# A change to a kernel

A Trainium2 kernel in raw Bass. Each change is traced through the code before it is run; then its result is given, and at the end why.

## The inputs

From the reference program:

~~~python
kernel_name = 'mk_adj_preln_d1_adj_r2_b2a7dd'
_drawn_inputs = setup_inputs
def setup_inputs(seed: int=0):
    np.random.seed(seed)
    _w = jnp.asarray
    def _rec_inputs():
        import jax
        import jax.numpy as jnp
        _gk = jax.random.key(seed)
        x = 7.22e-05 + 1 * jax.random.normal(jax.random.fold_in(_gk, 1), (4096, 512), jnp.float32)
        _a = jax.random.bernoulli(jax.random.fold_in(_gk, 2), 0.00195312, (4096, 4096))
        _a = jnp.logical_or(_a, jnp.swapaxes(_a, -1, -2))
        _a = jnp.logical_or(_a, jnp.eye(4096, dtype=bool))
        _af = _a.astype(jnp.float32)
        adj = _af
        return (x, adj)
    x, adj = _rec_inputs()
    def _L0_gnn_setup():
        import jax, jax.numpy as jnp
        import numpy as np
        N = 4096
        D = 512
        key = jax.random.key(seed)
        ks = jax.random.split(key, 13)
        w_scale = 1.0 / np.sqrt(D)
        inp = {'query': jax.random.normal(ks[0], (N, D), dtype=jnp.float32), 'key': jax.random.normal(ks[1], (N, D), dtype=jnp.float32), 'value': jax.random.normal(ks[2], (N, D), dtype=jnp.float32), 'adj_matrix': jax.random.randint(ks[3], (N, N), 0, 2).astype(jnp.float32), 'Wq': jax.random.normal(ks[4], (D, D), dtype=jnp.float32) * w_scale, 'bq': jax.random.normal(ks[5], (D,), dtype=jnp.float32) * 0.01, 'Wk': jax.random.normal(ks[6], (D, D), dtype=jnp.float32) * w_scale, 'bk': jax.random.normal(ks[7], (D,), dtype=jnp.float32) * 0.01, 'Wv': jax.random.normal(ks[8], (D, D), dtype=jnp.float32) * w_scale, 'bv': jax.random.normal(ks[9], (D,), dtype=jnp.float32) * 0.01, 'Wm': jax.random.normal(ks[10], (D, D), dtype=jnp.float32) * w_scale, 'bm': jax.random.normal(ks[11], (D,), dtype=jnp.float32) * 0.01}
        return inp
    _L0_gnn_all = _L0_gnn_setup()
    _L0_gnn_in = {k: v for k, v in _L0_gnn_all.items() if k in ('key', 'value', 'Wq', 'bq', 'Wk', 'bk', 'Wv', 'bv', 'Wm', 'bm')}
    del _L0_gnn_all
    return {'x': x, 'adj': adj, 'L0_gnn_key': _L0_gnn_in['key'], 'L0_gnn_value': _L0_gnn_in['value'], 'L0_gnn_Wq': _L0_gnn_in['Wq'], 'L0_gnn_bq': _L0_gnn_in['bq'], 'L0_gnn_Wk': _L0_gnn_in['Wk'], 'L0_gnn_bk': _L0_gnn_in['bk'], 'L0_gnn_Wv': _L0_gnn_in['Wv'], 'L0_gnn_bv': _L0_gnn_in['bv'], 'L0_gnn_Wm': _L0_gnn_in['Wm'], 'L0_gnn_bm': _L0_gnn_in['bm']}
def setup_inputs(seed=0):
    import zlib
    import numpy as np
    out = dict(_drawn_inputs(seed))
    spreads = {}
    factors = {'L0_gnn_bq': 64.0, 'L0_gnn_bk': 64.0, 'L0_gnn_bv': 6.089, 'L0_gnn_bm': 5.69}
    for name, (base, spread) in spreads.items():
        noise = np.random.default_rng([zlib.crc32(name.encode()), seed]).standard_normal(out[name].shape)
        drawn = base * np.exp(spread * noise) if base else spread * noise
        out[name] = jnp.asarray(drawn.astype(out[name].dtype))
    for name, factor in factors.items():
        out[name] = (out[name] * factor).astype(out[name].dtype)
    return out
~~~

## The kernel

This version passes the check below. Parts that the changes do not touch are left out, as marked.

~~~python
import concourse.bass as bass
from concourse import mybir
from contextlib import ExitStack
def adjacency_attention(nc, x, adj, key, value, Wq, bq, Wk, bk, Wv, bv, Wm, bm, out):
    fp32 = mybir.dt.float32
    fp16 = mybir.dt.float16
    bf16 = mybir.dt.bfloat16
    i32 = mybir.dt.int32
    ALU = mybir.AluOpType
    ACT = mybir.ActivationFunctionType
    X = mybir.AxisListType.X
    P = 128
    N, D = x.shape
    M = key.shape[0]
    ND = D // P
    CW = 512
    GW = 2 * CW
    G = M // GW
    PAIRS = 4
    BLK = 2 * PAIRS
# ... lines 21 to 26 left out
    OPS = 7
    HALF = D // 2
    EPS = 1e-5
    ROOT = float(N) ** 0.5
    TOP = 8192.0
    TOPQ = 4096.0
    PSCALE = 16384.0
# ... lines 34 to 36 left out
    ORDER = [1, 2, 5, 6, 3, 7, 4]
    Q_OP = {1: 0, 2: 1, 3: 6, 4: 2, 5: 3, 6: 4, 7: 5}
    K_OP = {1: 0, 2: 1, 3: 2, 4: 6, 5: 3, 6: 4, 7: 5}
# ... lines 40 to 42 left out
    with ctx:
        def sb(name, shape, dt=fp32):
            return ctx.enter_context(nc.sbuf_tensor(name, shape, dt))
        def sem(name):
            return ctx.enter_context(nc.semaphore(name))
        Kb = sb("Kb", [P, OPS, 4, 2, 2, P], fp16)
# ... lines 49 to 53 left out
        A_sb = sb("A_sb", [P, 2, ND, D], fp16)
        B_sb = sb("B_sb", [P, 2, ND, D], fp16)
        adjb = sb("adjb", [P, 2, GW])
        pT = sb("pT", [P, 4, 2, 4, P], fp16)
# ... lines 58 to 60 left out
        obias = sb("obias", [P, D])
        wrow = sb("wrow", [P, D])
        xq = sb("xq", [P, 2, D])
        xr = sb("xr", [P, D])
        row = sb("row", [P, 2, D], fp16)
# ... lines 66 to 73 stand in the diff
        wmax = sb("wmax", [P, 4])
        gmax = sb("gmax", [1, 8])
        ast, bst = sb("ast", [P, 8]), sb("bst", [P, 8])
        kst, vst = sb("kst", [P, 8]), sb("vst", [P, 8])
        kq = sb("kq", [P, 2])
# ... lines 79 to 85 left out
        cvec = sb("cvec", [P, BLK, 3])
        qst = sb("qst", [P, BLK, 5])
# ... lines 88 to 94 stand in the diff
        kd = nc.dram_tensor("k_pieces", (G, OPS, P, 4 * CW), fp16, kind="Internal").ap()
        vd = nc.dram_tensor("v_chunks", (G * VC, P, 2 * D), fp16, kind="Internal").ap()
# ... lines 97 to 99 left out
        O = [bank("O0"), bank("O1")]
        Mb = [bank("M0"), bank("M1")]
# ... lines 102 to 108 stand in the diff
        vflat = Vb[:, :, :, :].rearrange("p v h d -> p (v h d)").bitcast(fp32)
        Wm_sb = vflat[:, 0:2048].rearrange("p (k d) -> p k d", k=ND)
        Wv_sb = vflat[:, 2048:4096].rearrange("p (k d) -> p k d", k=ND)
        WmT = pT[:, :, :, :, :].rearrange("p s h m n -> p (s h m n)").bitcast(fp32).rearrange("p (k d) -> p k d", k=ND)
# ... lines 113 to 119 stand in the diff
        zt = [Zb[:, t, :, :].rearrange("p i n -> p (i n)") for t in range(2)]
# ... lines 121 to 134 stand in the diff
        def add_job(where, it, job):
# ... lines 136 to 188 left out
        for it in range(LAST):
# ... lines 190 to 194 left out
        A_PREP = {k: a for a, (w, k) in enumerate(AUX) if w == "prep"}
# ... lines 196 to 198 left out
        m_in, wv_in, bm_in, b_in = sem("m_in"), sem("wv_in"), sem("bm_in"), sem("b_in")
        kt_in = [sem(f"kt_in{g}") for g in range(8)]
        vt_in = [sem(f"vt_in{g}") for g in range(8)]
# ... lines 202 to 215 left out
        kt_mm, kt_hi, kt_lo, comb0 = sem("kt_mm"), sem("kt_hi"), sem("kt_lo"), sem("comb0")
        ident_ready, reps_ready = sem("ident_ready"), sem("reps_ready")
        start_mm, start_hi, start_act, start_dve = sem("start_mm"), sem("start_hi"), sem("start_act"), sem("start_dve")
        w_rows = sem("w_rows")
        ksq_a, ksq_d, vsq_a, vsq_d = sem("ksq_a"), sem("ksq_d"), sem("vsq_a"), sem("vsq_d")
        part_max, gm_flat, gm_max, gm_root, gm_all = (sem("part_max"), sem("gm_flat"), sem("gm_max"),
                                                      sem("gm_root"), sem("gm_all"))
        a_small, b_small, k_small, v_small = sem("a_small"), sem("b_small"), sem("k_small"), sem("v_small")
# ... lines 224 to 236 left out
        def wait(eng, s, v):
            if v > 0:
                eng.wait_ge(s, v)
# ... lines 240 to 253 left out
        def _(sp):
# ... lines 255 to 281 left out
            def job_send(n, h):
                job = JOBS[n]
                lo, hi = (0, 3) if h == 0 else (3, 7)
# ... lines 285 to 292 stand in the diff
                o = K_OP[p]
# ... lines 294 to 296 left out
                sp.dma_start(Kb[:, o, :, :, :, :].rearrange("p s h c n -> p (s h c n)"), kd[1, o, :, :]).then_inc(k_in[o], 16)
# ... lines 298 to 317 left out
            def store(k):
                wait(sp, res, k + 1)
                wait(sp, stored[k % 2], 16 * (k // 2))
# ... lines 321 to 333 stand in the diff
            wqv, wkv = [w.rearrange("(p k) d -> p k d", k=ND) for w in (Wq, Wk)]
# ... lines 335 to 345 left out
            job_send(0, 0)
# ... lines 347 to 360 stand in the diff
                if it >= 2:
# ... lines 362 to 367 left out
                    job_send(EARLY[it - 1], 1)
# ... lines 369 to 376 stand in the diff
                    x2_load(out_block(it - 3, 1))
# ... lines 378 to 413 left out
# ... lines 414 to 430 stand in the diff
        def _(pool):
            pool.memset(mhalf[:, :], -0.5)
# ... lines 433 to 439 stand in the diff
            pool.wait_ge(ident_ready, 1)
            pool.affine_select(out=ident[:, :], in_=ident[:, :], compare_op=ALU.not_equal, fill=1.0,
# ... lines 442 to 560 left out
        def _(pe):
# ... lines 562 to 565 left out
            def project(a, weights):
                wait(pe, ho_in, 16 * (a + 1))
                if a >= 2:
                    what, k = AUX[a - 2]
                    if what == "prep":
                        pe.wait_ge(m_free, k + 1)
                    else:
                        pe.wait_ge(res, k + 1)
                if a >= BLK and what == "prep":
                    pe.wait_ge(kx_lo, NR * sum(len(jobs) for it, jobs in KJ_AT.items() if it < k - BLK + 5))
                for f in range(ND):
                    last = split_product(Mb[a % 2][:, :], [ho[:, a % 2, h, f, :] for h in range(2)],
                                         [weights[:, h, f, :] for h in range(2)], f == 0, f == ND - 1)
                last.then_inc(proj, 1)
            def flat_max(c0, cols, n):
                pe.wait_ge(part_max, n)
                for c in range(cols):
                    last = nc.tensor.matmul(XB[0:1, c * P:(c + 1) * P], c0[:, c:c + 1], ident[:, :], start=True, stop=True)
# ... lines 584 to 590 stand in the diff
                    last = nc.tensor.matmul(A_BANKS[s][:, :], Wq_sb[:, k, s * P:(s + 1) * P], Wk_sb[:, k, :],
                                            start=(k == 0), stop=(k == ND - 1))
                    if k == ND - 1:
                        last.then_inc(start_mm, 1)
# ... lines 595 to 610 left out
# ... lines 611 to 625 stand in the diff
                left = HALF if o in (1, 2) else 0
                if o >= 3:
# ... lines 628 to 669 stand in the diff
# ... lines 670 to 690 left out
            def product(n, p):
                o, phase = K_OP[p], n // PAIRS
                if n % PAIRS == 0:
                    if phase == 0:
                        pe.wait_ge(kt_lo, 2 * (ORDER.index(p) + 1))
                    else:
                        pe.wait_ge(k_in[o], 16 * phase)
# ... lines 698 to 703 stand in the diff
                elif p == 2:
# ... lines 705 to 719 left out
                last.then_inc(prod, 1)
            def values(n, c):
                i, j = c // VC, c % VC
# ... lines 723 to 728 stand in the diff
# ... lines 729 to 733 left out
# ... lines 734 to 747 stand in the diff
                        product(n, p)
                    for _ in range(AFTER[at]):
                        if is_unit(v):
                            values(v, c)
# ... lines 752 to 760 stand in the diff
                    if at == 3 and it > 1:
                        for k in THROUGH_AT.get(it, []):
                            project(A_PREP[k], A_sb)
                    if at == 5 and out_block(it - 3, 1) is not None:
                        project(A_OUT[out_block(it - 3, 1)], B_sb)
# ... lines 766 to 780 stand in the diff
        def _(act):
# ... lines 782 to 788 left out
            for g in range(8):
# ... lines 790 to 795 stand in the diff
# ... lines 796 to 803 left out
            def square_k(g):
                act.wait_ge(kt_in[g], 16)
                wait(act, ksq_a, K_BY_ACT.index(g))
                nc.scalar.activation(a_scrap, K_TILE[g], ACT.Square, accum_out=ksum[:, g:g + 1]).then_inc(ksq_a, 1)
# ... lines 808 to 816 stand in the diff
                job = JOBS[n]
                x0, x1 = job_rows(n)
                act.wait_ge(q_scaled, 2 * job[1] + 2)
                wait(act, j_out[0], 16 * n)
                if n >= PAIRS:
                    act.wait_ge(kj_out, 16 * NK)
                nc.scalar.activation(qh[:, 0:2, 0, :], x0.rearrange("p (o d) -> p o d", o=2), ACT.Copy).then_inc(j_hi, 1)
                nc.scalar.activation(qh[:, 2, 0, :], x1[:, HALF:D], ACT.Copy).then_inc(j_hi, 1)
                wait(act, j_out[1], 16 * n)
                act.wait_ge(comb, 4 * n + 4)
                nc.scalar.activation(qh[:, 3:7, 0, :], cs[:, :, :], ACT.Copy).then_inc(j_hi, 1)
            def key_high(at):
# ... lines 829 to 835 stand in the diff
# ... lines 836 to 839 left out
                nc.scalar.activation(kstage[:, o0:o1, 0, :, :].rearrange("p o c n -> p o (c n)"),
                                     kx_bank(m, k)[:, 0:(o1 - o0) * HALF].rearrange("p (o d) -> p o d", o=o1 - o0),
                                     ACT.Copy, scale=kst[:, 4:5]).then_inc(kx_hi, 1)
# ... lines 843 to 849 stand in the diff
            square_k(1)
            act.wait_ge(start_mm, 1)
            nc.scalar.activation(wrow[:, :], O[1][:, :], ACT.Copy, scale=1.0 / (ROOT * HS))
            nc.scalar.activation(cst[:, :], Mb[1][:, 0:1], ACT.Copy, scale=1.0 / ROOT).then_inc(w_rows, 1)
            square_k(2)
            act.wait_ge(a_small, 5)
            for s in range(ND):
# ... lines 857 to 862 stand in the diff
            square_k(3)
            square_k(4)
            relu(3)
# ... lines 866 to 875 stand in the diff
                    wait(act, masked, 2 * (n - 1) + i + 1)
                    b = n // SPAN * BLK + 2 * (n % PAIRS) + i
                    act.dma_start(adjb[:, i, :], adj[b * P:(b + 1) * P, group(n) * GW:(group(n) + 1) * GW])\
                        .then_inc(adj_in[i], 16)
            kv = key.rearrange("(g t s p) d -> g s p t d", t=2, s=4, p=P)
            def kin_load(m):
                if m >= NK:
                    return
                g, t = KJOBS[m]
                if m > 2:
                    act.wait_ge(kx_mm, NR * (m - 1 if m > 3 else 0) + 2)
                    act.wait_ge(kc, 4 * (m if m > 3 else 1))
                elif m > 0:
                    act.wait_ge(v0_lo, 2)
                act.wait_ge(ksq_d, 2)
                act.dma_start(kin_of(m), kv[g, t, :, :, :]).then_inc(kin_in[m % 3], 16)
# ... lines 892 to 916 left out
            def snapshot(n, p, i, at):
# ... lines 918 to 922 left out
                nc.scalar.activation(Zb[:, n % 2, i, at * CW:(at + 1) * CW], BANK_OF[p][:, :], ACT.Copy).then_inc(snap, 1)
            def exponent(n, i):
                if not is_unit(n):
                    return
# ... lines 927 to 941 stand in the diff
                                     scale=PSCALE).then_inc(p_hi, 1)
# ... lines 943 to 965 left out
            for it in range(LAST):
# ... lines 967 to 977 left out
# ... lines 978 to 991 stand in the diff
# ... lines 992 to 1004 left out
                if it in V_CONV:
# ... lines 1006 to 1017 stand in the diff
                rounds_high(it, 4)
                if is_unit(n):
# ... lines 1020 to 1039 stand in the diff
                    relu(k)
# ... lines 1041 to 1049 left out
                if it == 3:
                    kin_load(4)
# ... lines 1052 to 1068 stand in the diff
                    kin_load(1)
                    kin_load(2)
        @block.vector
        def _(dve):
            def ln_stats(k):
                s = k % 2
                dve.wait_ge(x_in[s], 16 * (k // 2 + 1))
                nc.vector.bn_stats(bn[:, s, :], xq[:, s, :]).then_inc(bn_ready, 1)
                dve.wait_ge(bn_ready, k + 1)
                nc.vector.bn_aggr(mv[:, s, :], bn[:, s, :]).then_inc(stats_ready, 1)
# ... lines 1079 to 1083 left out
            def dot(k):
                dve.wait_ge(h_lo, k + 1)
                dve.wait_ge(w_rows, 1)
                wait(dve, u_chain, 2 * (k - BLK) + 2)
                nc.vector.tensor_tensor_reduce(out=xq[:, k % 2, :], in0=xq[:, k % 2, :], in1=wrow[:, :], scale=1.0,
                                               scalar=cst[:, 0:1], op0=ALU.mult, op1=ALU.add,
                                               accum_out=cvec[:, k % BLK, 2:3]).then_inc(dotted, 1)
# ... lines 1091 to 1110 left out
            def units(k):
                kk, u16 = k % BLK, k % (2 * BLK)
                dve.wait_ge(q_chain, 4 * k + 3)
                nc.vector.tensor_scalar(unit[:, u16:u16 + 1], qst[:, kk, 2:3], kq[:, 0:1], None, ALU.mult)
                nc.vector.tensor_scalar(per[:, u16:u16 + 1], qst[:, kk, 3:4], kq[:, 1:2], None, ALU.mult).then_inc(u_chain, 1)
                dve.wait_ge(dotted, k + 1)
                dve.wait_ge(u_chain, 2 * k + 1)
                nc.vector.tensor_scalar(rs[:, u16, :], cvec[:, kk, :], per[:, u16:u16 + 1], None, ALU.mult).then_inc(u_chain, 1)
            def scale_of(st, chain, src, least, top, unit_of):
                nc.vector.tensor_scalar_max(st[:, 0:1], src, least).then_inc(chain, 1)
                dve.wait_ge(chain, 1)
                nc.vector.tensor_scalar(st[:, 2:3].bitcast(i32), st[:, 0:1].bitcast(i32), EXPONENT, None,
                                        ALU.bitwise_and).then_inc(chain, 1)
                dve.wait_ge(chain, 2)
                nc.vector.reciprocal(st[:, 3:4], st[:, 2:3]).then_inc(chain, 1)
                nc.vector.tensor_scalar(st[:, 5:6], st[:, 2:3], unit_of, None, ALU.mult).then_inc(chain, 1)
                dve.wait_ge(chain, 4)
                nc.vector.tensor_scalar(st[:, 4:5], st[:, 3:4], top, None, ALU.mult).then_inc(chain, 1)
                nc.vector.tensor_scalar(st[:, 6:7], st[:, 3:4], 1.0 / unit_of, None, ALU.mult).then_inc(chain, 1)
            def largest(at, weights):
                for m, w in enumerate(weights):
                    last = nc.vector.tensor_reduce(wmax[:, at + m:at + m + 1], w.rearrange("p k d -> p (k d)"), X,
                                                   ALU.max, apply_absolute_value=True)
                last.then_inc(part_max, 1)
            def widest(c, n, cols):
                dve.wait_ge(gm_flat, n)
                return nc.vector.tensor_reduce(gmax[0:1, c:c + cols], XB[0:1, 0:cols * P].rearrange("p (c n) -> p c n", c=cols), X, ALU.max)
# ... lines 1138 to 1165 left out
            for s in range(ND):
                dve.wait_ge(start_hi, s + 1)
                nc.vector.scalar_tensor_tensor(out=A_sb[:, 1, s, :], in0=A_BANKS[s][:, :], scalar=ast[:, 4:5], in1=A_sb[:, 0, s, :],
# ... lines 1169 to 1181 stand in the diff
            def round_low(m, k):
                dve.wait_ge(kx_hi, NR * m + k + 1)
                o0, o1 = ROUNDS[k]
                nc.vector.scalar_tensor_tensor(out=kstage[:, o0:o1, 1, :, :].rearrange("p o c n -> p o (c n)"),
# ... lines 1186 to 1188 left out
                                               op0=ALU.mult, op1=ALU.subtract).then_inc(kx_lo, 1)
            def rounds_low(it, *ats):
                for at in ats:
                    for m, k in rounds_at(it, at):
# ... lines 1193 to 1199 stand in the diff
                    m = 2 * at + c
# ... lines 1201 to 1236 stand in the diff
                dve.wait_ge(gmw, 2)
# ... lines 1238 to 1247 stand in the diff
                nc.vector.tensor_reduce(vst[:, 0:1], vsum[:, :], X, ALU.max).then_inc(part_max, 1)
                widest(6, 4, 1).then_inc(gm_max, 1)
                dve.wait_ge(gm_all, 4)
# ... lines 1251 to 1279 left out
            def largest_of(n, i):
# ... lines 1281 to 1285 left out
                nc.vector.tensor_tensor_reduce(out=z, in0=drop[:, :], in1=z, scale=1.0,
# ... lines 1287 to 1293 stand in the diff
                    return
                kk, g = blk8(n, i), group(n)
# ... lines 1296 to 1335 left out
            for it in range(LAST):
# ... lines 1337 to 1350 left out
                small(u, 1)
# ... lines 1352 to 1359 stand in the diff
                    units(3)
# ... lines 1361 to 1388 left out
                if is_unit(n):
# ... lines 1390 to 1399 stand in the diff
# ... lines 1400 to 1404 left out
                if it == 0:
                    evict_q(4)
# ... lines 1407 to 1420 stand in the diff
                if it == 1:
                    evict_q(6)
# ... lines 1423 to 1431 stand in the diff
                        nc.vector.scalar_tensor_tensor(out=Vb[:, 4 * t:4 * t + 4, 1, :], in0=V_TILE[6 + t].rearrange("p (j d) -> p j d", j=4),
                                                       scalar=vst[:, 4:5], in1=Vb[:, 4 * t:4 * t + 4, 0, :],
                                                       op0=ALU.mult, op1=ALU.subtract).then_inc(v0_lo, 1)
# ... lines 1435 to 1448 left out
    for i, (shape, dtype) in enumerate(_OUTS):
# ... lines 1450 to 1454 left out
~~~

## The check

Each version is built for the chip and then run in the instruction-level simulator with its race detector on. The run must end, and the outputs must be finite and agree with the reference within bounds. A version can fail by a data race, a semaphore race, a deadlock, NaN or inf, wrong values, a read of memory that it has not written, or a refusal by the build. The simulator fills memory that was never written with NaN and refuses most reads of bytes that still belong to an earlier tile.

## Change 1, to the kernel above

~~~diff
--- before.py
+++ after.py
@@ -66,8 +66,8 @@
         ho = sb("ho", [P, 2, 2, ND, P], fp16)
         cs = sb("cs", [P, 4, HALF])
         qh = sb("qh", [P, OPS, 2, HALF], fp16)
-        kin = sb("kin", [P, 2, D])
-        vin = sb("vin", [P, 2, D])
+        kv4 = sb("kv4", [P, 4, D])
+        ones = sb("ones", [1, P])
         ident = sb("ident", [P, P])
         bqc, bkc, bvc = sb("bqc", [P, ND]), sb("bkc", [P, ND]), sb("bvc", [P, ND])
         ksum, vsum = sb("ksum", [P, 8]), sb("vsum", [P, 8])
@@ -88,7 +88,7 @@
         unit = sb("unit", [P, 2 * BLK])
         per = sb("per", [P, 2 * BLK])
         rs = sb("rs", [P, 2 * BLK, 3])
-        mrun, nb = sb("mrun", [P, BLK, G]), sb("nb", [P, BLK, G])
+        mrun, nb = sb("mrun", [P, BLK, G]), sb("nb", [P, 2])
         ps, corr = sb("ps", [P, BLK, G]), sb("corr", [P, BLK, G])
         lsum = sb("lsum", [P, BLK, G])
         rcp = sb("rcp", [P, 2, 2])
@@ -102,7 +102,7 @@
         XB = bank("XB")
         BANK_OF = {1: Sb, 6: Sb, 7: Sb, 2: Sc, 4: Sc, 5: Se, 3: Se}
         A_BANKS = [Sb, Sc, Se, O[0]]
-        ones = vin[0:1, 0, 0:P]
+        kin, vin = kv4[:, 0:2, :], kv4[:, 2:4, :]
         oflat = Oacc[:, :, :].rearrange("p b d -> p (b d)")
         Wq_sb = oflat[:, 0:2048].rearrange("p (k d) -> p k d", k=ND)
         Wk_sb = oflat[:, 2048:4096].rearrange("p (k d) -> p k d", k=ND)
@@ -113,7 +113,8 @@
         reps = ph[:, :, :, :, :].rearrange("p s t h d -> p (s t h d)").bitcast(fp32)
         def rep(i):
             return reps[:, i * ND * P:(i + 1) * ND * P].rearrange("p (k n) -> p k n", k=ND)
-        bqrep, bkrep, bvrep = rep(0), rep(1), rep(2)
+        bqrep, bkrep = rep(0), rep(1)
+        bvrep = xr[:, :].rearrange("p (k n) -> p k n", k=ND)
         kflat = Kb[:, :, :, :, :, :].rearrange("p o s h c n -> p (o s h c n)").bitcast(fp32)
         qflat = qrow[:, :, :].rearrange("p b d -> p (b d)")
         qTflat = qT[:, :, :, :, :, :].rearrange("p r o h c n -> p (r o h c n)").bitcast(fp32)
@@ -121,14 +122,12 @@
         K_TILE = [zt[0], zt[1], qflat[:, 0:2048], qflat[:, 2048:4096],
                   kflat[:, 0:2048], kflat[:, 2048:4096], kflat[:, 4096:6144], qTflat[:, 0:2048]]
         V_ORDER = [2, 3, 4, 5, 6, 7, 0, 1]
-        v_slots = [oflat[:, 0:2048], oflat[:, 2048:4096], pT[:, :, :, :, :].rearrange("p s h m n -> p (s h m n)").bitcast(fp32)]
-        V_TILE = [v_slots[s] for s in (0, 1, 2, 0, 1, 0, 1, 0)]
-        V_AFTER = [None, None, None, 0, 1, 3, 4, 5]
-        V_BY_ACT, V_BY_DVE = [2, 0, 4, 6, 7], [1, 3, 5]
+        V_TILE = [adjb[:, :, :].rearrange("p i n -> p (i n)"), reps, kv4[:, :, :].rearrange("p t d -> p (t d)"),
+                  qTflat[:, 3072:5120], qTflat[:, 5120:7168], kflat[:, 5120:7168], oflat[:, 0:2048], oflat[:, 2048:4096]]
+        V_BY_ACT, V_BY_DVE = [0, 5, 3, 6, 7], [1, 2, 4]
         K0C = oflat.rearrange("p (t s d) -> p t s d", t=4, s=4)
-        KT_BANKS = [O[0], O[1], XB]
+        KT_BANKS = [O[1], XB]
         a_scrap = drop[:, :].bitcast(bf16)
-        d_scrap = kin[:, :, :].rearrange("p t d -> p (t d)").bitcast(bf16)
         vout = xr[:, :].bitcast(fp16).rearrange("p (h d) -> p h d", h=2)
         JOBS = [("Q", 0), ("Q", 1)]
         EARLY, END = {}, {}
@@ -285,8 +284,11 @@
                 wait(sp, j_lo_p, 3 * n + 2 + h)
                 n0 = (job[1] // PAIRS - 1) * SPAN + 12 + job[1] % PAIRS
                 wait(sp, prod, OPS * (n0 + 1))
-                if job[1] < 2:
+                if n < 2:
                     sp.wait_ge(ksq_d, 2)
+                if 0 < n < PAIRS:
+                    sp.wait_ge(vsq_a, 3)
+                    sp.wait_ge(vsq_d, 3)
                 sp.dma_start_transpose(qT[:, job[1] % PAIRS, lo:hi, :, :, :].rearrange("p o h c n -> p (o h c) n"),
                                        qh[:, lo:hi, :, :].rearrange("p o h d -> p (o h d)")).then_inc(j_out[h], 16)
             def k_load(n, p):
@@ -321,13 +323,7 @@
                 sp.dma_start(out[k * P:(k + 1) * P, :], Oacc[:, k % BLK, :]).then_inc(stored[k % 2], 16)
             vt = value.rearrange("(g j p) d -> g p j d", p=P, j=4)
             def v_tile(n):
-                m = V_AFTER[n]
-                if m in V_BY_ACT:
-                    sp.wait_ge(vsq_a, V_BY_ACT.index(m) + 1)
-                elif m in V_BY_DVE:
-                    sp.wait_ge(vsq_d, V_BY_DVE.index(m) + 1)
-                elif n < 2:
-                    sp.wait_ge(kt_mm, 2 * OPS)
+                sp.wait_ge(kt_mm, 2 * OPS)
                 sp.dma_start(V_TILE[n].rearrange("p (j d) -> p j d", j=4), vt[V_ORDER[n], :, :, :]).then_inc(vt_in[n], 16)
             x_load(0)
             x_load(1)
@@ -347,14 +343,12 @@
             job_send(0, 1)
             prep_T(4)
             prep_T(5)
-            v_tile(2)
-            v_tile(0)
-            v_tile(1)
             job_send(1, 0)
             job_send(1, 1)
             x_load(6)
             x_load(7)
-            v_tile(3)
+            v_tile(6)
+            v_tile(7)
             for it in range(LAST):
                 n, u, v = it, it - 1, it - 2
                 p_T(it - 2, 1, 1)
@@ -369,8 +363,6 @@
                 if it - 1 in END:
                     job_send(END[it - 1], 0)
                     job_send(END[it - 1], 1)
-                if it == 1:
-                    v_tile(6)
                 if out_block(it - 4, 1) is not None:
                     store(out_block(it - 4, 1))
                 if out_block(it - 3, 1) is not None:
@@ -414,17 +406,13 @@
                 if v % PAIRS == PAIRS - 1 and v >= 0:
                     for j in range(4, VC - 1):
                         v_load(VC * (v // PAIRS + 1) + j)
-                if it == 1:
-                    v_tile(7)
                 if n == PAIRS - 1:
                     k_load(n, 4)
                 if v % PAIRS == PAIRS - 1 and v >= 0:
                     v_load(VC * (v // PAIRS + 1) + VC - 1)
                 if it == 0:
-                    v_tile(4)
                     for k in IN_AT[0]:
                         prep_T(k)
-                    v_tile(5)
             for s in range(2):
                 sp.wait_ge(stored[s], 16 * (NB // 2))
         @block.gpsimd
@@ -433,7 +421,7 @@
             pool.memset(half[:, :], 0.5)
             pool.memset(hscale[:, :], HS)
             pool.memset(eps[:, :], EPS)
-            pool.memset(ones, 1.0)
+            pool.memset(ones[:, :], 1.0)
             pool.memset(cvec[:, :, 0:1], 1e-5)
             pool.memset(cvec[:, :, 1:2], -1e9)
             pool.memset(ident[:, :], 0.0).then_inc(ident_ready, 1)
@@ -584,7 +572,7 @@
                 last.then_inc(gm_flat, 1)
             def spread_max(c, s, n):
                 pe.wait_ge(s, n)
-                nc.tensor.matmul(XB[:, 300:301], ones, gmax[0:1, c:c + 1], start=True, stop=True).then_inc(gm_all, 1)
+                nc.tensor.matmul(XB[:, 300:301], ones[0:1, :], gmax[0:1, c:c + 1], start=True, stop=True).then_inc(gm_all, 1)
             def a_chunk(k):
                 pe.wait_ge(w_in[k], 32)
                 for s in range(ND):
@@ -611,15 +599,6 @@
             for k in range(ND):
                 last = nc.tensor.matmul(XB[:, :], bqrep[:, k, :], Wk_sb[:, k, :], start=(k == 0), stop=(k == ND - 1))
             last.then_inc(start_mm, 1)
-            pe.wait_ge(start_dve, ND)
-            project(0, A_sb)
-            pe.wait_ge(w_rows, 1)
-            project(1, A_sb)
-            project(2, A_sb)
-            pe.wait_ge(w_rows, 2)
-            flat_max(kst[:, 0:1], 1, 2)
-            spread_max(5, gm_root, 1)
-            project(3, A_sb)
             def key_transposes(at):
                 o = K_OP[ORDER[at]]
                 rows = zt[1 if o == 2 else 0].rearrange("p (s d) -> p s d", s=4)
@@ -628,42 +607,35 @@
                     pe.wait_ge(comb0, {3: 1, 4: 2, 5: 3, 6: 4}[o])
                 for c in range(2):
                     m = 2 * at + c
-                    wait(pe, kt_lo, m - 2)
+                    wait(pe, kt_lo, m - 1)
                     if m == 0:
-                        pe.wait_ge(start_dve, ND)
+                        pe.wait_ge(w_rows, 1)
                     if m == 1:
-                        pe.wait_ge(w_rows, 1)
-                    if m == 2:
                         pe.wait_ge(k_small, 1)
+                        pe.wait_ge(b_small, 1)
                     for s in range(4):
                         src = rows[:, s, left + c * P:left + (c + 1) * P] if o < 3 else K0C[:, o - 3, s, c * P:(c + 1) * P]
-                        last = nc.tensor.transpose(KT_BANKS[m % 3][:, s * P:(s + 1) * P], src, ident[:, :])
+                        last = nc.tensor.transpose(KT_BANKS[m % 2][:, s * P:(s + 1) * P], src, ident[:, :])
                     last.then_inc(kt_mm, 1)
             wmv = Wm_sb.rearrange("f s (e k) -> f s k e", k=ND)
             def weight_transposes():
                 pe.wait_ge(m_in, 16)
-                pe.wait_ge(kt_lo, 2 * OPS)
                 for k in range(ND):
-                    if k >= 2:
-                        pe.wait_ge(start_act, k - 1)
                     for s in range(ND):
-                        last = nc.tensor.transpose(O[k % 2][:, s * P:(s + 1) * P], wmv[:, s, k, :], ident[:, :])
+                        last = nc.tensor.transpose(A_BANKS[k][:, s * P:(s + 1) * P], wmv[:, s, k, :], ident[:, :])
                     last.then_inc(start_mm, 1)
             def b_product(s):
                 if s == 0:
                     pe.wait_ge(wv_in, 16)
-                if s < 2:
-                    pe.wait_ge(start_act, ND)
-                else:
-                    pe.wait_ge(start_dve, ND + s - 1)
+                pe.wait_ge(start_act, ND)
                 for k in range(ND):
-                    last = nc.tensor.matmul(O[s % 2][:, :], Wv_sb[:, k, s * P:(s + 1) * P], WmT[:, k, :],
+                    last = nc.tensor.matmul(A_BANKS[s][:, :], Wv_sb[:, k, s * P:(s + 1) * P], WmT[:, k, :],
                                             start=(k == 0), stop=(k == ND - 1))
                 last.then_inc(start_mm, 1)
             def out_bias():
-                pe.wait_ge(b_small, 1)
+                pe.wait_ge(start_dve, 2 * ND)
                 for k in range(ND):
-                    last = nc.tensor.matmul(XB[:, :], bvrep[:, k, :], WmT[:, k, :], start=(k == 0), stop=(k == ND - 1))
+                    last = nc.tensor.matmul(O[0][:, :], bvrep[:, k, :], WmT[:, k, :], start=(k == 0), stop=(k == ND - 1))
                 last.then_inc(start_mm, 1)
             def key_round(m, k):
                 rows = kin_of(m)
@@ -698,6 +670,8 @@
                 if group(n) == 0:
                     j = JOB_AT[("Q", n // SPAN * PAIRS + n % PAIRS)]
                     pe.wait_ge(j_out[0 if Q_OP[p] < 3 else 1], 16 * (j + 1))
+                if n == 0 and p == 1:
+                    pe.wait_ge(start_dve, 2 * ND)
                 if p == 1:
                     wait(pe, cadd, 4 * (n - 1) + 3)
                     wait(pe, snap, 4 * (n - 1) + 4)
@@ -723,6 +697,8 @@
                 phase = n // PAIRS
                 if j % 4 == 0:
                     pe.wait_ge(pT_in[2 * i + j // 4], 16 * (n + 1))
+                if n == 0 and c == 0:
+                    pe.wait_ge(start_dve, 2 * ND + 1)
                 if j == 0:
                     wait(pe, oacc, 2 * (n - 1) + i + 1)
                 if i == 0 and n % PAIRS == 0:
@@ -734,14 +710,29 @@
                 last = split_product(O[i][:, :], [pT[:, 2 * i + j // 4, h, j % 4, :] for h in range(2)],
                                      [Vb[:, (phase * VC + j) % VS, h, :] for h in range(2)], j == 0, j == VC - 1)
                 last.then_inc(pv, 1)
+            pe.wait_ge(start_dve, ND)
+            project(0, A_sb)
+            pe.wait_ge(w_rows, 1)
+            project(1, A_sb)
+            project(2, A_sb)
+            weight_transposes()
+            pe.wait_ge(w_rows, 2)
+            flat_max(kst[:, 0:1], 1, 2)
+            spread_max(5, gm_root, 1)
+            project(3, A_sb)
+            b_product(0)
+            b_product(1)
+            flat_max(wmax[:, 2:4], 2, 3)
+            spread_max(3, gm_max, 3)
+            b_product(2)
+            b_product(3)
+            key_transposes(0)
+            key_transposes(1)
             for it in range(LAST):
                 n, v = it, it - 2
                 c = 0
                 for at, p in enumerate(ORDER):
                     if it == 0:
-                        if at == 0:
-                            key_transposes(0)
-                            key_transposes(1)
                         if at + 2 < OPS:
                             key_transposes(at + 2)
                     if is_unit(n):
@@ -752,9 +743,7 @@
                         c += 1
                     for m, k in rounds_at(it, at):
                         key_round(m, k)
-                    if at == 1 and it == 1:
-                        b_product(2)
-                        b_product(3)
+                    if at == 3 and it == 0:
                         out_bias()
                     if at == 2 and out_block(it - 3, 0) is not None:
                         project(A_OUT[out_block(it - 3, 0)], B_sb)
@@ -766,15 +755,9 @@
                 if it == 0:
                     project(A_PREP[4], A_sb)
                     project(A_PREP[5], A_sb)
-                    weight_transposes()
-                    flat_max(wmax[:, 2:4], 2, 3)
-                    spread_max(3, gm_max, 3)
-                    b_product(0)
-                    b_product(1)
                 if it == 1:
                     project(A_PREP[6], A_sb)
                     project(A_PREP[7], A_sb)
-                    pe.wait_ge(start_dve, ND + ND + 1)
                     flat_max(vst[:, 0:1], 1, 4)
                     spread_max(7, gm_root, 2)
         @block.scalar
@@ -790,6 +773,13 @@
                 act.dma_start(K_TILE[g].rearrange("p (j d) -> p j d", j=4), kt[g, :, :, :]).then_inc(kt_in[g], 16)
             act.dma_start(Wm_sb, Wm.rearrange("(k p) d -> p k d", p=P)).then_inc(m_in, 16)
             act.dma_start(Wv_sb, Wv.rearrange("(p k) d -> p k d", k=ND)).then_inc(wv_in, 16)
+            vt = value.rearrange("(g j p) d -> g p j d", p=P, j=4)
+            def v_tile(n):
+                act.dma_start(V_TILE[n].rearrange("p (j d) -> p j d", j=4), vt[V_ORDER[n], :, :, :]).then_inc(vt_in[n], 16)
+            v_tile(0)
+            v_tile(2)
+            v_tile(3)
+            v_tile(4)
             def relu(k):
                 wait(act, xn_ready, k + 1)
                 wait(act, ho_in, 16 * A_PREP[k])
@@ -808,9 +798,9 @@
             def square_v(n):
                 act.wait_ge(vt_in[n], 16)
                 act.wait_ge(ksq_a, len(K_BY_ACT))
-                wait(act, vsq_a, V_BY_ACT.index(n) if n == 7 else 0)
                 if n >= 6:
                     act.wait_ge(p_lo, 2)
+                    wait(act, vsq_a, V_BY_ACT.index(n))
                 scrap = V_TILE[n] if n < 6 else zt[0]
                 nc.scalar.activation(scrap, V_TILE[n], ACT.Square, accum_out=vsum[:, n:n + 1]).then_inc(vsq_a, 1)
             def job_high(n):
@@ -829,7 +819,9 @@
                 for c in range(2):
                     m = 2 * at + c
                     act.wait_ge(kt_mm, m + 1)
-                    nc.scalar.activation(Kb[:, K_OP[ORDER[at]], :, 0, c, :], KT_BANKS[m % 3][:, :].rearrange("p (s n) -> p s n", s=4),
+                    if K_OP[ORDER[at]] >= 5:
+                        act.wait_ge(vsq_a, V_BY_ACT.index(5) + 1)
+                    nc.scalar.activation(Kb[:, K_OP[ORDER[at]], :, 0, c, :], KT_BANKS[m % 2][:, :].rearrange("p (s n) -> p s n", s=4),
                                          ACT.Copy, scale=kst[:, 4:5]).then_inc(kt_hi, 1)
             def round_high(m, k):
                 act.wait_ge(kx_mm, NR * m + k + 1)
@@ -843,7 +835,7 @@
             def b_high(s):
                 act.wait_ge(start_mm, 11 + s)
                 act.wait_ge(b_small, 5)
-                nc.scalar.activation(B_sb[:, 0, s, :], O[s % 2][:, :], ACT.Copy, scale=bst[:, 4:5]).then_inc(start_hi, 1)
+                nc.scalar.activation(B_sb[:, 0, s, :], A_BANKS[s][:, :], ACT.Copy, scale=bst[:, 4:5]).then_inc(start_hi, 1)
             relu(0)
             square_k(0)
             relu(1)
@@ -857,6 +849,7 @@
                 act.wait_ge(start_mm, 2 + s)
                 nc.scalar.activation(A_sb[:, 0, s, :], A_BANKS[s][:, :], ACT.Copy, scale=ast[:, 4:5]).then_inc(start_hi, 1)
             act.wait_ge(start_mm, 6)
+            v_tile(1)
             act.wait_ge(a_small, 6)
             nc.scalar.activation(qbias[:, :], XB[:, :], ACT.Copy, scale=ast[:, 6:7]).then_inc(w_rows, 1)
             relu(2)
@@ -866,10 +859,18 @@
             q_scale(0)
             q_scale(1)
             square_k(6)
+            act.wait_ge(ksq_a, len(K_BY_ACT))
+            v_tile(5)
+            job_high(0)
+            for k in range(ND):
+                act.wait_ge(start_mm, 7 + k)
+                nc.scalar.activation(WmT[:, k, :], A_BANKS[k][:, :], ACT.Copy).then_inc(start_act, 1)
             act.wait_ge(k_small, 5)
+            square_v(0)
+            for k in range(ND):
+                b_high(k)
             key_high(0)
             key_high(1)
-            job_high(0)
             key_high(2)
             def adj_load(n, i):
                 if is_unit(n):
@@ -927,15 +928,17 @@
                 kk, g, u16 = blk8(n, i), group(n), blk16(n, i)
                 act.wait_ge(nbd, 2 * n + i + 1)
                 if g > 0:
-                    nc.scalar.activation(corr[:, kk, g:g + 1], mrun[:, kk, g - 1:g], ACT.Exp, bias=nb[:, kk, g:g + 1],
+                    nc.scalar.activation(corr[:, kk, g:g + 1], mrun[:, kk, g - 1:g], ACT.Exp, bias=nb[:, i:i + 1],
                                          scale=unit[:, u16:u16 + 1])
                 z = Zb[:, n % 2, i, :]
-                nc.scalar.activation(z, z, ACT.Exp, bias=nb[:, kk, g:g + 1], scale=unit[:, u16:u16 + 1],
+                nc.scalar.activation(z, z, ACT.Exp, bias=nb[:, i:i + 1], scale=unit[:, u16:u16 + 1],
                                      accum_out=ps[:, kk, g:g + 1]).then_inc(expd, 1)
             def p_high(n, i):
                 if not is_unit(n):
                     return
                 act.wait_ge(expd, 2 * n + i + 1)
+                if n == 0:
+                    act.wait_ge(vsq_d, 1)
                 for t in range(2):
                     wait(act, pT_in[2 * i + t], 16 * n)
                 nc.scalar.activation(ph[:, i, :, 0, :], Zb[:, n % 2, i, :].rearrange("p (t d) -> p t d", t=2), ACT.Copy,
@@ -978,14 +981,15 @@
                 rounds_high(it, 0)
                 absolute(u, 1)
                 if it == 0:
+                    act.wait_ge(vsq_a, 1)
                     adj_load(0, 0)
                     adj_load(0, 1)
-                    kin_load(0)
                 else:
                     adj_load(n, 1)
                 if it == 0:
                     key_high(3)
                     key_high(4)
+                    square_v(5)
                 if it in V_CONV:
                     value_high(V_CONV[it][0])
                 rounds_high(it, 1)
@@ -1006,12 +1010,16 @@
                     v_store(V_CONV[it][0])
                 if it == 0:
                     key_high(6)
+                    square_v(3)
                     relu(4)
                     q_scale(2)
                     q_scale(3)
                     relu(5)
                     job_high(1)
                 p_high(u, 1)
+                if it == 1:
+                    square_v(6)
+                    square_v(7)
                 rounds_high(it, 3)
                 if it in EARLY:
                     job_high(EARLY[it])
@@ -1020,20 +1028,11 @@
                     snapshot(n, 7, 1, 0)
                     k_load(n, 3)
                     k_load(n, 7)
-                if it == 0:
-                    square_v(2)
-                    square_v(0)
                 absolute(n, 0)
                 adj_load(n + 1, 0)
                 if it > 1 and it + 1 in V_CONV:
                     vin_load(V_CONV[it + 1][0])
                 rounds_high(it, 5)
-                if it == 0:
-                    for k in range(ND):
-                        act.wait_ge(start_mm, 7 + k)
-                        act.wait_ge(vsq_a, 1)
-                        nc.scalar.activation(WmT[:, k, :], O[k % 2][:, :], ACT.Copy).then_inc(start_act, 1)
-                    square_v(4)
                 for k in THROUGH_AT.get(it, []):
                     q_scale(k)
                 for k in IN_AT.get(it, []):
@@ -1052,17 +1051,12 @@
                 if it in KJ_AT:
                     k_send(KJ_AT[it][-1])
                 if it == 0:
-                    b_high(0)
-                    b_high(1)
-                if it == 1:
-                    square_v(6)
-                    square_v(7)
-                    b_high(2)
-                    b_high(3)
-                    act.wait_ge(v_small, 5)
+                    act.wait_ge(vsq_d, 2)
+                    kin_load(0)
                     vin_load(V_CONV[2][0])
                     vin_load(V_CONV[2][1])
-                    act.wait_ge(start_mm, 15)
+                if it == 1:
+                    act.wait_ge(v_small, 5)
                     for t in range(2):
                         nc.scalar.activation(Vb[:, 4 * t:4 * t + 4, 0, :], V_TILE[6 + t].rearrange("p (j d) -> p j d", j=4),
                                              ACT.Copy, scale=vst[:, 4:5]).then_inc(v0_hi, 1)
@@ -1169,13 +1163,11 @@
                                                op0=ALU.mult, op1=ALU.subtract).then_inc(start_dve, 1)
             def square_k(g):
                 dve.wait_ge(kt_in[g], 16)
-                wait(dve, ksq_d, (g - 5) // 2)
                 rows = K_TILE[g]
-                nc.vector.tensor_tensor_reduce(out=d_scrap, in0=rows, in1=rows, scale=1.0, scalar=0.0, op0=ALU.mult,
+                nc.vector.tensor_tensor_reduce(out=rows, in0=rows, in1=rows, scale=1.0, scalar=0.0, op0=ALU.mult,
                                                op1=ALU.add, accum_out=ksum[:, g:g + 1]).then_inc(ksq_d, 1)
             def square_v(n):
                 dve.wait_ge(vt_in[n], 16)
-                dve.wait_ge(ksq_d, 2)
                 rows = V_TILE[n]
                 nc.vector.tensor_tensor_reduce(out=rows, in0=rows, in1=rows, scale=1.0, scalar=0.0, op0=ALU.mult,
                                                op1=ALU.add, accum_out=vsum[:, n:n + 1]).then_inc(vsq_d, 1)
@@ -1193,7 +1185,7 @@
                         round_low(m, k)
             def b_low(s):
                 dve.wait_ge(start_hi, ND + s + 1)
-                nc.vector.scalar_tensor_tensor(out=B_sb[:, 1, s, :], in0=O[s % 2][:, :], scalar=bst[:, 4:5], in1=B_sb[:, 0, s, :],
+                nc.vector.scalar_tensor_tensor(out=B_sb[:, 1, s, :], in0=A_BANKS[s][:, :], scalar=bst[:, 4:5], in1=B_sb[:, 0, s, :],
                                                op0=ALU.mult, op1=ALU.subtract).then_inc(start_dve, 1)
             def key_low(at):
                 for c in range(2):
@@ -1201,36 +1193,9 @@
                     o = K_OP[ORDER[at]]
                     dve.wait_ge(kt_hi, m + 1)
                     nc.vector.scalar_tensor_tensor(out=Kb[:, o, :, 1, c, :],
-                                                   in0=KT_BANKS[m % 3][:, :].rearrange("p (s n) -> p s n", s=4),
+                                                   in0=KT_BANKS[m % 2][:, :].rearrange("p (s n) -> p s n", s=4),
                                                    scalar=kst[:, 4:5], in1=Kb[:, o, :, 0, c, :],
                                                    op0=ALU.mult, op1=ALU.subtract).then_inc(kt_lo, 1)
-            square_k(5)
-            evict_q(0)
-            dot(2)
-            evict_q(1)
-            dot(3)
-            square_k(7)
-            dve.wait_ge(ksq_a, 6)
-            dve.wait_ge(ksq_d, 2)
-            nc.vector.tensor_reduce(kst[:, 0:1], ksum[:, :], X, ALU.max).then_inc(part_max, 1)
-            widest(4, 2, 1).then_inc(gm_max, 1)
-            dve.wait_ge(gm_all, 2)
-            scale_of(kst, k_small, XB[:, 300:301], 2.0 ** -40, TOPQ, 1.0 / (TOPQ * TOPQ * ROOT))
-            dve.wait_ge(k_small, 6)
-            nc.vector.tensor_tensor(kq[:, 0:1], kst[:, 5:6], ast[:, 5:6], ALU.mult)
-            nc.vector.tensor_tensor(kq[:, 1:2], kst[:, 6:7], ast[:, 6:7], ALU.mult).then_inc(k_small, 1)
-            key_low(0)
-            key_low(1)
-            dve.wait_ge(k_small, 7)
-            units(0)
-            units(1)
-            key_low(2)
-            ln_stats(4)
-            ln_stats(5)
-            def largest_b():
-                dve.wait_ge(m_in, 16)
-                dve.wait_ge(wv_in, 16)
-                largest(2, (Wm_sb, Wv_sb))
             def scale_b():
                 dve.wait_ge(gm_max, 2)
                 widest(0, 3, 2).then_inc(gmw, 1)
@@ -1238,10 +1203,41 @@
                 nc.vector.tensor_tensor(gmax[0:1, 3:4], gmax[0:1, 0:1], gmax[0:1, 1:2], ALU.mult).then_inc(gm_max, 1)
                 dve.wait_ge(gm_all, 3)
                 scale_of(bst, b_small, XB[:, 300:301], 2.0 ** -40, 2 * TOP / D, D / (2 * TOP))
+            square_k(5)
+            evict_q(0)
+            dot(2)
+            evict_q(1)
+            dot(3)
+            square_k(7)
+            dve.wait_ge(m_in, 16)
+            nc.vector.tensor_reduce(wmax[:, 2:3], Wm_sb.rearrange("p k d -> p (k d)"), X, ALU.max, apply_absolute_value=True)
+            dve.wait_ge(ksq_a, 6)
+            dve.wait_ge(ksq_d, 2)
+            nc.vector.tensor_reduce(kst[:, 0:1], ksum[:, :], X, ALU.max).then_inc(part_max, 1)
+            widest(4, 2, 1).then_inc(gm_max, 1)
+            dve.wait_ge(gm_all, 2)
+            scale_of(kst, k_small, XB[:, 300:301], 2.0 ** -40, TOPQ, 1.0 / (TOPQ * TOPQ * ROOT))
+            dve.wait_ge(wv_in, 16)
+            nc.vector.tensor_reduce(wmax[:, 3:4], Wv_sb.rearrange("p k d -> p (k d)"), X, ALU.max,
+                                    apply_absolute_value=True).then_inc(part_max, 1)
+            dve.wait_ge(k_small, 6)
+            nc.vector.tensor_tensor(kq[:, 0:1], kst[:, 5:6], ast[:, 5:6], ALU.mult)
+            nc.vector.tensor_tensor(kq[:, 1:2], kst[:, 6:7], ast[:, 6:7], ALU.mult).then_inc(k_small, 1)
+            dve.wait_ge(k_small, 7)
+            units(0)
+            units(1)
+            scale_b()
+            for k in range(ND):
+                b_low(k)
+            key_low(0)
+            key_low(1)
+            key_low(2)
+            ln_stats(4)
+            ln_stats(5)
             def bias_out():
                 dve.wait_ge(start_mm, 15)
                 dve.wait_ge(bm_in, 16)
-                nc.vector.tensor_tensor(obias[:, :], XB[:, :], obias[:, :], ALU.add).then_inc(start_dve, 1)
+                nc.vector.tensor_tensor(obias[:, :], O[0][:, :], obias[:, :], ALU.add).then_inc(start_dve, 1)
             def value_scale():
                 dve.wait_ge(vsq_a, len(V_BY_ACT))
                 dve.wait_ge(vsq_d, len(V_BY_DVE))
@@ -1287,7 +1283,7 @@
                                                scalar=mrun[:, kk, g - 1:g] if g > 0 else -3.4e38,
                                                op0=ALU.add, op1=ALU.max, accum_out=mrun[:, kk, g:g + 1]).then_inc(maxd, 1)
                 dve.wait_ge(maxd, 2 * n + i + 1)
-                nc.vector.tensor_scalar(nb[:, kk, g:g + 1], mrun[:, kk, g:g + 1], unit[:, u16:u16 + 1], -1.0, ALU.mult, ALU.mult)\
+                nc.vector.tensor_scalar(nb[:, i:i + 1], mrun[:, kk, g:g + 1], unit[:, u16:u16 + 1], -1.0, ALU.mult, ALU.mult)\
                     .then_inc(nbd, 1)
             def row_sum(n, i):
                 if not is_unit(n):
@@ -1352,8 +1348,10 @@
                 largest_of(u, 1)
                 row_sum(u, 0)
                 if it == 0:
+                    square_v(1)
                     key_low(3)
                     key_low(4)
+                    square_v(2)
                     evict_q(2)
                     units(2)
                     evict_q(3)
@@ -1390,10 +1388,8 @@
                     add_up(n, 7, 1, 1, 4 * n + 4)
                 rounds_low(it, 5)
                 if it == 0:
-                    square_v(1)
-                    largest_b()
-                if it == 1:
-                    square_v(5)
+                    square_v(4)
+                    bias_out()
                 small(n, 0)
                 if is_unit(n):
                     add_up(n, 4, 1, 0, 4 * n + 4)
@@ -1407,14 +1403,10 @@
                     units(4)
                     evict_q(5)
                     units(5)
-                    scale_b()
                     ln_stats(6)
                     ln_stats(7)
                     normalise(6)
                     normalise(7)
-                    square_v(3)
-                    b_low(0)
-                    b_low(1)
                     dot(6)
                     dot(7)
                 rounds_low(it, 6)
@@ -1423,9 +1415,6 @@
                     units(6)
                     evict_q(7)
                     units(7)
-                    b_low(2)
-                    b_low(3)
-                    bias_out()
                     value_scale()
                     for t in range(2):
                         dve.wait_ge(v0_hi, t + 1)
~~~

### Trace

Step 1. Hunks in order.
- `kin`/`vin` become views of `kv4` [P,4,D]; `ones` becomes a [1,P] tensor; `nb` shrinks to [P,2].
- `bvrep` moves to `xr`. `V_TILE` now lies in `adjb`, `reps`, `kv4`, `qTflat`, `kflat` and `oflat`. `KT_BANKS` becomes [O[1], XB]; `d_scrap` goes.
- SP: `job_send` gains `vsq_*` waits; `v_tile` waits only for `kt_mm` 14 and serves tiles 6 and 7.
- PE: weight transposes, B products and key transposes 0 and 1 move before the loop and use `A_BANKS`; `out_bias` moves to O[0].
- ACT: issues tiles 0, 2, 3, 4, 1, 5; squares, WmT copies and `b_high` move; new waits before `adj_load`, `p_high`, `key_high` and `kin_load(0)`.
- DVE: in-place `square_k`; the scale_b, b_low, bias_out and square_v calls move.

Step 2. Space. `kv4` takes the 8192 bytes of the old pair, `ones` adds 512 and `nb` drops from 8*G*4 = 128 bytes (M = 4096 gives G = 4) to 8. Growth in declared sizes is 392 bytes per partition. The total cannot be formed from the printed lines.

Step 3. Sizes. `reps` must hold 2048 fp32: ph carries s, t, h of 2 and d of 512, so 4096 fp16, which fits. `qT` is 4*7*2*2*128 = 14336 fp16 = 7168 fp32, so tile 4 ends exactly at its end. `Kb` is 7*4*2*2*128 fp16 = 7168 fp32, so tile 5 (5120:7168) is exactly ops 5 and 6.

Step 4. Tile 5 against K_TILE[6] (4096:6144). `act.wait_ge(ksq_a, len(K_BY_ACT))` comes just before `v_tile(5)`, after `square_k(6)`. Can `key_high` overwrite tile 5 before its square? ORDER gives op 5 at at=5 and op 6 at at=6; both wait for `vsq_a` 2. ACT squares 0, 5, 3, 6, 7, so 2 means tile 5, and `square_v(5)` is issued before those calls.

Step 5. qT. Slot stride is 1792 fp32. Slot 1 is 1792 to 3583 and overlaps tile 3 (3072:5120); slots 2 and 3 overlap tiles 3 and 4. Jobs 1 to 3 wait for `vsq_a` 3 (0, 5, 3) and `vsq_d` 3 (1, 2, 4). Slot 0 meets only K_TILE[7], covered by `ksq_d` 2.
Does SP, held at `job_send(1, 0)`, block DVE before `square_v(4)`? Behind it SP has x_load(6), x_load(7), tiles 6 and 7 and the loop. DVE calls `ln_stats(6)` after `square_v(4)`, and prep_T(4), prep_T(5) precede the block. Unit 0 needs only job 0. No cycle appears.

Step 6. Other value tiles. Tile 0 in `adjb`: `act.wait_ge(vsq_a, 1)` stands before `adj_load(0, 0)`, with `square_v(0)` already issued. Tile 1 in `reps`: loaded after `start_mm` 6, when the PE has read bqrep and bkrep; `p_high` of unit 0 waits for `vsq_d` 1. Tile 2 in `kv4`: `kin_load(0)` and the vin loads follow `vsq_d` 2, which is tile 2. Tiles 6 and 7 cover K0C and wait for all 14 `kt_mm`.

Step 7. Semaphore numbers. `start_mm`: 1, A 2 to 5, bias row 6, weight transposes 7 to 10, B 11 to 14, out_bias 15; the consumers wait for 7+k, 11+s and 15. `part_max`: A 1, keys 2, the Wv reduction 3 (the Wm reduction is earlier on the same in-order engine), values 4. The `gm_max` and `gm_all` order A, K, B, V is kept.

Step 8. Bank XB. Can `flat_max(wmax[:, 2:4], 2, 3)` write into XB before the key scale is read from column 300? `part_max` 3 is raised after `scale_of(kst, ...)`, which itself waits on `k_small`, so the read is finished. Key transpose m=1 into XB waits for `k_small` 1 and `b_small` 1. The removed wait for `start_dve` 9 before the value maximum held XB until `bias_out` had read it, and `bias_out` now reads O[0]; `part_max` 4 is raised in `value_scale`, after `key_low(6)`.

Step 9. A_BANKS and O[0]. `start_dve` 4 frees them for the weight transposes; `start_act` 4 is required before any B product. Product (0,1) waits for `start_dve` 8, covering Sb, Sc and Se. `out_bias` takes O[0] after 8, and `values(0, 0)` waits for 9, raised by `bias_out`. O[1] opens with `w_rows` 1.

Step 10. Two key banks with `wait(pe, kt_lo, m - 1)`. m=2 needs 1, m=9 needs 8, m=13 needs 12. The old wait for m=13 was 11, already inside `key_low(5)`; m=9 needed 7, inside `key_low(3)`. The calls that must have run are the same, so no new cycle arises there.

Step 11. Start-up cycle check. PE: weight transposes, key maximum (part_max 2), spread, project(3), b_product(0) needing `start_act` 4. ACT: square_k(6), job_high(0), WmT copies, then k_small 5, square_v(0), b_high. DVE: K scale, Wv maximum, units, scale_b, b_low. `job_high(0)` waits for `comb` 4, whose producer is left out; of its printed inputs, q_scale(0) and evict_q(0) precede it. DVE's `gm_all` 3 needs B products 0 and 1 only. The chain goes forward.

Step 12. WmT sits in `pT`. Product (0,3) follows `out_bias` on the PE, and the probabilities of unit 0 depend on that product, so the first p transposes come after the WmT reads. `Vb` over Wv_sb: the removed wait for `start_mm` 15 is replaced by `b_high(3)` having waited for 14. `bvrep` in `xr`: vout comes at it >= 2, after `out_bias` at it=0; the lines that write vout are left out.

Step 13. `nb` reuse. DVE writes column i for unit n+1 while ACT may still read it for n? `row_sum(u, 0)` is called before the next `largest_of(n, 0)`, and it consumes `ps`, which the exponent writes last; its wait is in left-out lines, as is the call for i=1. No printed line shows a reversal.

Step 14. `square_v(6)` at it=1 writes zt[0] after `p_lo` 2, with p_high(0,1) already issued; tile 7 waits for `vsq_a` 4. In-place `square_k` spoils tiles 5 and 7, but the group 0 transposes read only zt[0], zt[1] and K0C.

Step 15. No printed line gives a fault. The riskiest new access is the job 1 transpose into qT over tile 3, closed by `sp.wait_ge(vsq_a, 3)`; next is the `nb` reuse, whose closing wait is unseen. The forecast is a pass, with residual risk in the hidden Pool order, the `nb` ordering and the space total.

Verdict before the run: it passes the check (chance of passing: 75 in 100).

### Result

The version passed the check.

## Why change 1 passed

A near version failed with a data race:

~~~text
RaceCondition: Single-core race (core 0)
WRITE(kv4) without proper synchronization with prior op WRITE(kv4) that updates vt_in2 to 16, but this WRITE only waited on vt_in2 >= 0. The prior op is SDMA packets on HWDGE queue of Activation (qActDynamicHW) engines 0,1,2,3,4,5,6,7,8,9,10,11,12,13,14,15 (#15 on engine 0).
Prior Instruction I-11187 : ACT DMACopy out=[dt.float32@kv4_set:[[2048, 128], [512, 4], [1, 512]]] in=[dt.float32@in_L0_gnn_value_dram_set+1048576:[[512, 128], [65536, 4], [1, 512]]] queue=qActDynamicHW mode=Copy oob_is_err=True cce_op=AluOpType.bypass single_packet=False ant_dge_precooked=True  update:S[vt_in2]+=16
[cut]
~~~

From that version to this one:

~~~diff
--- before.py
+++ after.py
@@ -129,5 +129,4 @@
         KT_BANKS = [O[1], XB]
         a_scrap = drop[:, :].bitcast(bf16)
-        d_scrap = kin[:, :, :].rearrange("p t d -> p (t d)").bitcast(bf16)
         vout = xr[:, :].bitcast(fp16).rearrange("p (h d) -> p h d", h=2)
         JOBS = [("Q", 0), ("Q", 1)]
@@ -873,4 +872,5 @@
             key_high(0)
             key_high(1)
+            key_high(2)
             def adj_load(n, i):
                 if is_unit(n):
@@ -988,5 +988,4 @@
                     adj_load(n, 1)
                 if it == 0:
-                    key_high(2)
                     key_high(3)
                     key_high(4)
@@ -1165,7 +1164,6 @@
             def square_k(g):
                 dve.wait_ge(kt_in[g], 16)
-                wait(dve, ksq_d, (g - 5) // 2)
                 rows = K_TILE[g]
-                nc.vector.tensor_tensor_reduce(out=d_scrap, in0=rows, in1=rows, scale=1.0, scalar=0.0, op0=ALU.mult,
+                nc.vector.tensor_tensor_reduce(out=rows, in0=rows, in1=rows, scale=1.0, scalar=0.0, op0=ALU.mult,
                                                op1=ALU.add, accum_out=ksum[:, g:g + 1]).then_inc(ksq_d, 1)
             def square_v(n):
@@ -1234,4 +1232,5 @@
             key_low(0)
             key_low(1)
+            key_low(2)
             ln_stats(4)
             ln_stats(5)
@@ -1350,5 +1349,4 @@
                 row_sum(u, 0)
                 if it == 0:
-                    key_low(2)
                     square_v(1)
                     key_low(3)
~~~

The easiest place to break was the start of `kv4`. `v_tile(2)` is issued early on the Activation queue with no wait and fills all four rows per partition, and `kin` is now `kv4[:, 0:2, :]`.

The near version still had `d_scrap` on `kin`, and the DVE `square_k(5)` and `square_k(7)` wrote it. They waited for `kt_in` and `ksq_d`, never for `vt_in[2]`. The message shows the prior write: the DMA of `kv4`, source offset 1048576, which is value block 4 = `V_ORDER[2]`. The second write had waited only for `vt_in2 >= 0`. Its instruction is cut off; it is likely a `square_k`.

Here `out=rows` puts the squares into K_TILE[5] or K_TILE[7], whose DMA the same function has awaited through `kt_in[g]`. Until `act.wait_ge(vsq_d, 2)` before `kin_load(0)`, the only other writer of `kv4` in the printed lines is then the in-place `square_v(2)`, which waits for `vt_in[2]`. The spoiled rows are not needed: group 0 transposes read `zt` and `K0C`.

The kernel before the change used the same scratch safely, because no value tile lay there and `kin_load` waits for `ksq_d` 2. The message decides the rule: a write must be ordered after a DMA write to the same bytes. The DMA skill page agrees that only the full completion count shows the data has landed.

On a chip. No chip run of this version is shown, and a pass in the simulator leaves that open.

The trace in hindsight. Partly the real cause. Step 14 cleared the in-place `square_k`, and step 6 closed the exit of tile 2, but neither asked who else writes `kv4` while that DMA is in flight; only step 1's "`d_scrap` goes" touches it. Step 5 is false in "slots 2 and 3 overlap tiles 3 and 4": with the stride of 1792, slot 3 spans 5376 to 7167 and meets only tile 4. Its waits still cover both tiles. Step 10 is false in "The calls that must have run are the same": that holds for odd m, but for even m the new wait reaches one call further; m=8 needed `kt_lo` 6, the end of `key_low(2)`, and now needs 7, inside `key_low(3)`. Step 1 is wrong if it means that the key transposes use `A_BANKS`; they use `KT_BANKS`. The other counts hold: 392 bytes in declared sizes, `start_mm` 15, `kt_lo` 12 for m=13. Step 11 on `comb`, step 12 on the vout writes, step 13 on `nb` and step 2 on the space total rested on left-out lines; the pass settles them for the build and simulator.

To carry over. When a DMA is moved earlier into a buffer made by merging others, list every scratch alias of that buffer and check that each writer is ordered against the DMA, at its start as well as at its end.
